# A change to a kernel

A Trainium2 kernel in Tile. Each change is traced through the code before it is run; then its result is given, and at the end why.

## The reference

~~~python
import numpy as np
import jax
import jax.numpy as jnp
def _softmax(x, axis=-1):
    return jax.nn.softmax(x, axis=axis)
def _gelu(x):
    return jax.nn.gelu(x, approximate=True)
def _silu(x):
    return jax.nn.silu(x)
def _sigmoid(x):
    return jax.nn.sigmoid(x)
def _layernorm(x, axis=-1, eps=1e-05):
    m = jnp.mean(x, axis=axis, keepdims=True)
    v = jnp.var(x, axis=axis, keepdims=True)
    return (x - m) / jnp.sqrt(v + eps)
def _scatter_add(tgt, idx, src, axis=0):
    return tgt.at[idx].add(src)
def _segment_sum(src, seg, n):
    return jax.ops.segment_sum(src, seg, n)
kernel_name = 'mk_prb_d1_jaxref_r4_2cd30c'
def setup_inputs(seed: int=0):
    np.random.seed(seed)
    _w = jnp.asarray
    def _L0_attn_setup():
        import jax, jax.numpy as jnp
        import numpy as np
        NUM_HEADS = 16
        HIDDEN = 256
        HEAD_DIM = HIDDEN // NUM_HEADS
        B, L = (1, 512)
        key = jax.random.key(seed)
        ks = jax.random.split(key, 5)
        scale = 1.0 / np.sqrt(HIDDEN)
        x = jax.random.normal(ks[0], (B, L, HIDDEN), dtype=jnp.float32)
        Wq = jax.random.normal(ks[1], (HIDDEN, HIDDEN), dtype=jnp.float32) * scale
        Wk = jax.random.normal(ks[2], (HIDDEN, HIDDEN), dtype=jnp.float32) * scale
        Wv = jax.random.normal(ks[3], (HIDDEN, HIDDEN), dtype=jnp.float32) * scale
        Wo = jax.random.normal(ks[4], (HIDDEN, HIDDEN), dtype=jnp.float32) * scale
        return {'x': x, 'Wq': Wq, 'Wk': Wk, 'Wv': Wv, 'Wo': Wo}
    _L0_attn_in = _L0_attn_setup()
    def _L0_ffn_setup():
        import jax, jax.numpy as jnp
        import numpy as np
        B, S, H, I, E, TOP_K = (1, 512, 256, 512, 8, 2)
        key = jax.random.key(seed)
        ks = jax.random.split(key, 6)
        x = jax.random.normal(ks[0], (B, S, H), dtype=jnp.float32)
        Wr = jax.random.normal(ks[1], (H, E), dtype=jnp.float32) * (1.0 / np.sqrt(H))
        br = jnp.zeros((E,), dtype=jnp.float32)
        W1 = jax.random.normal(ks[2], (E, H, I), dtype=jnp.float32) * (1.0 / np.sqrt(H))
        W3 = jax.random.normal(ks[3], (E, H, I), dtype=jnp.float32) * (1.0 / np.sqrt(H))
        W2 = jax.random.normal(ks[4], (E, I, H), dtype=jnp.float32) * (1.0 / np.sqrt(I))
        return {'x': x, 'Wr': Wr, 'br': br, 'W1': W1, 'W3': W3, 'W2': W2}
    _L0_ffn_in = _L0_ffn_setup()
    _d = {'L0_attn_x': _L0_attn_in['x'], 'L0_attn_Wq': _L0_attn_in['Wq'], 'L0_attn_Wk': _L0_attn_in['Wk'], 'L0_attn_Wv': _L0_attn_in['Wv'], 'L0_attn_Wo': _L0_attn_in['Wo'], 'L0_ffn_Wr': _L0_ffn_in['Wr'], 'L0_ffn_br': _L0_ffn_in['br'], 'L0_ffn_W1': _L0_ffn_in['W1'], 'L0_ffn_W3': _L0_ffn_in['W3'], 'L0_ffn_W2': _L0_ffn_in['W2']}
    _x0 = _d['L0_attn_x']
    _d['L0_attn_x'] = jax.random.normal(jax.random.fold_in(jax.random.key(seed), 1), (8, 1024, 256), dtype=_x0.dtype)
    del _x0
    return _d
def reference(L0_attn_x, L0_attn_Wq, L0_attn_Wk, L0_attn_Wv, L0_attn_Wo, L0_ffn_Wr, L0_ffn_br, L0_ffn_W1, L0_ffn_W3, L0_ffn_W2):
    def _L0_attn_ref(x, Wq, Wk, Wv, Wo):
        import jax, jax.numpy as jnp
        import numpy as np
        NUM_HEADS = 16
        HIDDEN = 256
        HEAD_DIM = HIDDEN // NUM_HEADS
        B, L = (1, 512)
        Bx, Lx, _ = x.shape
        q = (x @ Wq.T).reshape(Bx, Lx, NUM_HEADS, HEAD_DIM)
        k = (x @ Wk.T).reshape(Bx, Lx, NUM_HEADS, HEAD_DIM)
        v = (x @ Wv.T).reshape(Bx, Lx, NUM_HEADS, HEAD_DIM)
        q = jax.nn.elu(q) + 1.0
        k = jax.nn.elu(k) + 1.0
        kv = jnp.einsum('blhd,blhe->blhde', k, v)
        kv_cumsum = jnp.cumsum(kv, axis=1)
        k_cumsum = jnp.cumsum(k, axis=1)
        out = jnp.einsum('blhd,blhde->blhe', q, kv_cumsum)
        denom = jnp.clip(jnp.einsum('blhd,blhd->blh', q, k_cumsum), 1e-06, None)
        out = out / denom[..., None]
        return out.reshape(Bx, Lx, HIDDEN) @ Wo.T
    def _L0_ffn_ref(x, Wr, br, W1, W3, W2):
        import jax, jax.numpy as jnp
        import numpy as np
        B, S, H, I, E, TOP_K = (1, 512, 256, 512, 8, 2)
        logits = jnp.einsum('bsh,he->bse', x, Wr) + br
        routing_weights, expert_indices = jax.lax.top_k(logits, TOP_K)
        routing_weights = jax.nn.softmax(routing_weights, axis=-1)
        c = jnp.sum(jax.nn.one_hot(expert_indices, E, dtype=x.dtype) * routing_weights[..., None], axis=-2)
        gate = jnp.einsum('bsh,ehi->besi', x, W1)
        up = jnp.einsum('bsh,ehi->besi', x, W3)
        h = jax.nn.silu(gate) * up
        y = jnp.einsum('besi,eih->besh', h, W2)
        out = jnp.einsum('bse,besh->bsh', c, y)
        return out
    x = L0_attn_x
    xn = _layernorm(x, axis=-1)
    x = x + _L0_attn_ref(xn, L0_attn_Wq, L0_attn_Wk, L0_attn_Wv, L0_attn_Wo) + _L0_ffn_ref(xn, L0_ffn_Wr, L0_ffn_br, L0_ffn_W1, L0_ffn_W3, L0_ffn_W2)
    return x
~~~

## The kernel

This version passes the check below.

~~~python
from contextlib import ExitStack
import concourse.bass as bass
import concourse.tile as tile
from concourse import mybir
from concourse._compat import with_exitstack
from concourse.masks import make_identity
F32 = mybir.dt.float32
I32 = mybir.dt.int32
AF = mybir.ActivationFunctionType
ALU = mybir.AluOpType
AX = mybir.AxisListType
P = 128
HEADS = 16
HD = 16
HALF = P // HD
PAIR = 2 * HD
EPS_NORM = 1e-5
EPS_DEN = 1e-6
@with_exitstack
def tile_attention_moe(
    ctx: ExitStack,
    tc: tile.TileContext,
    x: bass.AP,
    wqT: bass.AP,
    wkT: bass.AP,
    wvT: bass.AP,
    woT: bass.AP,
    wr: bass.AP,
    br: bass.AP,
    w1: bass.AP,
    w3: bass.AP,
    w2: bass.AP,
    out: bass.AP,
):
    nc = tc.nc
    B, L, H = x.shape
    E, _, I = w1.shape
    KC = H // P
    IC = I // P
    TB = 512
    NCH = TB // P
    N = B * L
    NBLK = N // TB
    BLK_PER_SEQ = L // TB
    NT = N // P
    NS = 2 * NT
    assert NS == P
    NF = NS + E - 1
    NFP = NF + 1
    xf = x.flatten_outer_dims().rearrange("(t c p) h -> t p c h", p=P, c=NCH)
    of = out.flatten_outer_dims().rearrange("(t c p) h -> t p c h", p=P, c=NCH)
    const = ctx.enter_context(tc.tile_pool(name="const", bufs=1))
    dram = ctx.enter_context(tc.tile_pool(name="dram", bufs=1, space=bass.MemoryType.DRAM))
    xpool = ctx.enter_context(tc.tile_pool(name="xpool", bufs=3))
    one = ctx.enter_context(tc.tile_pool(name="one", bufs=1))
    two = ctx.enter_context(tc.tile_pool(name="two", bufs=2))
    three = ctx.enter_context(tc.tile_pool(name="three", bufs=3))
    four = ctx.enter_context(tc.tile_pool(name="four", bufs=4))
    ps_mm = ctx.enter_context(tc.tile_pool(name="ps_mm", bufs=4, space=bass.MemoryType.PSUM))
    ps_y = ctx.enter_context(tc.tile_pool(name="ps_y", bufs=2, space=bass.MemoryType.PSUM))
    ps_t = ctx.enter_context(tc.tile_pool(name="ps_t", bufs=2, space=bass.MemoryType.PSUM))
    xn_d = dram.tile([N, H], F32, name="xn_d")
    xnT_d = dram.tile([NBLK, P, KC * TB], F32, name="xnT_d")
    base_d = dram.tile([NBLK, P, NCH * H], F32, name="base_d")
    y_d = dram.tile([2 * N + P, H], F32, name="y_d")
    xn_f = xn_d.rearrange("(t c p) h -> t p c h", p=P, c=NCH)
    y_f = y_d[0 : 2 * N, :].rearrange("(j t c p) h -> j t p c h", p=P, c=NCH, j=2)
    def load_x(t, name="xb"):
        xb = xpool.tile([P, NCH, H], F32, tag="xb", name=f"{name}{t}")
        nc.sync.dma_start(out=xb, in_=xf[t])
        return xb
    xbs = {t: load_x(t) for t in range(2)}
    wq_sb = const.tile([P, KC, H], F32, name="wq_sb")
    wkv_sb = const.tile([P, KC, 2, H], F32, name="wkv_sb")
    wo_sb = const.tile([P, KC, H], F32, name="wo_sb")
    wr_sb = const.tile([P, KC, E], F32, name="wr_sb")
    br_sb = const.tile([P, E], F32, name="br_sb")
    nc.scalar.dma_start(out=wr_sb, in_=wr.rearrange("(k p) e -> p k e", p=P))
    nc.scalar.dma_start(out=br_sb, in_=br.partition_broadcast(P))
    nc.scalar.dma_start(out=wq_sb, in_=wqT.rearrange("(k p) o -> p k o", p=P))
    nc.scalar.dma_start(out=wkv_sb[:, :, 0, :], in_=wkT.rearrange("(k p) o -> p k o", p=P))
    nc.scalar.dma_start(out=wkv_sb[:, :, 1, :], in_=wvT.rearrange("(k p) o -> p k o", p=P))
    nc.scalar.dma_start(out=wo_sb, in_=woT.rearrange("(k p) o -> p k o", p=P))
    w13_sb = const.tile([P, E * 2 * KC * I], F32, name="w13_sb")
    w2_sb = const.tile([P, E * IC * H], F32, name="w2_sb")
    w13_v = w13_sb.rearrange("p (e s k i) -> p e s k i", e=E, s=2, k=KC)
    w2_v = w2_sb.rearrange("p (e c h) -> p e c h", e=E, c=IC)
    def load_expert(e):
        nc.scalar.dma_start(out=w13_v[:, e, 0], in_=w1[e].rearrange("(k p) i -> p k i", p=P))
        nc.scalar.dma_start(out=w13_v[:, e, 1], in_=w3[e].rearrange("(k p) i -> p k i", p=P))
        nc.scalar.dma_start(out=w2_v[:, e], in_=w2[e].rearrange("(c p) h -> p c h", p=P))
    ident = const.tile([P, P], F32, name="ident")
    make_identity(nc, ident)
    causal = const.tile([P, P], F32, name="causal")
    nc.gpsimd.memset(causal, 1.0)
    nc.gpsimd.affine_select(
        out=causal, in_=causal, pattern=[[1, P]], compare_op=ALU.is_ge,
        fill=0.0, base=0, channel_multiplier=-1,
    )
    before = const.tile([P, P], F32, name="before")
    nc.gpsimd.memset(before, 1.0)
    nc.gpsimd.affine_select(
        out=before, in_=before, pattern=[[1, P]], compare_op=ALU.is_ge,
        fill=0.0, base=-1, channel_multiplier=-1,
    )
    ones = const.tile([P, P], F32, name="ones")
    nc.gpsimd.memset(ones, 1.0)
    own = const.tile([P, HALF], F32, name="own")
    nc.gpsimd.memset(own, 1.0)
    nc.gpsimd.affine_select(
        out=own, in_=own, pattern=[[-HD, HALF]], compare_op=ALU.is_ge,
        fill=0.0, base=0, channel_multiplier=1,
    )
    nc.gpsimd.affine_select(
        out=own, in_=own, pattern=[[HD, HALF]], compare_op=ALU.is_ge,
        fill=0.0, base=HD - 1, channel_multiplier=-1,
    )
    def iota(name, n, step, base, mult):
        it = const.tile([P, n], F32, name=name)
        nc.gpsimd.iota(
            it, pattern=[[step, n]], base=base, channel_multiplier=mult,
            allow_small_or_imprecise_dtypes=True,
        )
        return it
    cols = iota("cols", NFP, 1, 0, 0)
    desc = iota("desc", E, -1, E, 0)
    spare = iota("spare", 1, 0, 2 * N + 1, 1)
    ids = iota("ids", NS, P, 1, 1)
    neg_half = const.tile([P, NCH], F32, name="neg_half")
    nc.gpsimd.memset(neg_half, -0.5)
    own4 = const.tile([P, 4], F32, name="own4")
    nc.vector.tensor_tensor(own4, own[:, 0:4], own[:, 4:8], ALU.add)
    heads = const.tile([P, P], F32, name="heads")
    nc.vector.tensor_copy(
        heads.rearrange("p (h d) -> p h d", d=HD), own.unsqueeze(2).to_broadcast([P, HALF, HD])
    )
    va = const.tile([P, NCH, HALF, 2, PAIR], F32, name="va")
    nc.gpsimd.memset(va, 0.0)
    causal_b = causal.unsqueeze(1).to_broadcast([P, 4, P])
    own_q = own4.unsqueeze(2).to_broadcast([P, 4, P])
    heads_b = heads.unsqueeze(1).to_broadcast([P, KC, P])
    lg_all = const.tile([P, NT, E], F32, name="lg_all")
    def norm_route(t, xb):
        st = two.tile([P, NCH, 6], F32, tag="st", name="st")
        mv = two.tile([P, NCH, 2], F32, tag="mv", name="mv")
        for c in range(NCH):
            nc.vector.bn_stats(st[:, c, :], xb[:, c, :])
            nc.vector.bn_aggr(mv[:, c, :], st[:, c, :])
        ve = two.tile([P, NCH], F32, tag="ve", name="ve")
        nc.vector.tensor_scalar(ve, mv[:, :, 1], EPS_NORM, None, ALU.add)
        rstd = two.tile([P, NCH], F32, tag="rstd", name="rstd")
        nc.gpsimd.tensor_tensor(rstd, ve, neg_half, ALU.pow)
        xn = two.tile([P, NCH, H], F32, tag="big", name="xn")
        for c in range(NCH):
            nc.vector.tensor_scalar(
                xn[:, c, :], xb[:, c, :], mv[:, c, 0:1], rstd[:, c : c + 1],
                ALU.subtract, ALU.mult,
            )
        nc.sync.dma_start(out=xn_f[t], in_=xn)
        xnT = two.tile([P, KC, TB], F32, tag="xnT", name="xnT")
        for k in range(KC):
            tp = ps_t.tile([P, TB], F32, tag="t", name="tp")
            for c in range(NCH):
                nc.tensor.transpose(
                    tp[:, bass.ts(c, P)], xn[:, c, bass.ts(k, P)], ident
                )
            nc.scalar.copy(xnT[:, k, :], tp)
        nc.sync.dma_start(out=xnT_d[t], in_=xnT.rearrange("p k l -> p (k l)"))
        lg_ps = ps_y.tile([P, NCH, E], F32, tag="y", name="lg_ps")
        for c in range(NCH):
            for k in range(KC):
                nc.tensor.matmul(
                    lg_ps[:, c, :], lhsT=xnT[:, k, bass.ts(c, P)], rhs=wr_sb[:, k, :],
                    start=(k == 0), stop=(k == KC - 1),
                )
        nc.vector.tensor_tensor(
            lg_all[:, bass.ts(t, NCH), :], lg_ps,
            br_sb.unsqueeze(1).to_broadcast([P, NCH, E]), ALU.add,
        )
    for t in range(NBLK):
        norm_route(t, xbs.pop(t))
        if t + 2 < NBLK:
            xbs[t + 2] = load_x(t + 2)
        if t % 2:
            load_expert(t // 2)
    def big(name):
        return two.tile([P, NS, E], F32, tag="big", name=name)
    hit = big("hit")
    desc_b = desc.unsqueeze(1).to_broadcast([P, NT, E])
    best = const.tile([P, 2, NT], F32, name="best")
    cand = big("cand")
    lg = lg_all
    for j in range(2):
        nc.vector.tensor_reduce(best[:, j], lg, op=ALU.max, axis=AX.X)
        same = cand[:, bass.ts(j, NT), :]
        nc.vector.tensor_tensor(
            same, lg, best[:, j].unsqueeze(2).to_broadcast([P, NT, E]), ALU.is_equal
        )
        nc.vector.tensor_tensor(same, same, desc_b, ALU.mult)
        first = two.tile([P, NT], F32, tag="first", name="first")
        nc.vector.tensor_reduce(first, same, op=ALU.max, axis=AX.X)
        nc.vector.tensor_tensor(
            hit[:, bass.ts(j, NT), :], desc_b, first.unsqueeze(2).to_broadcast([P, NT, E]),
            ALU.is_equal,
        )
        if j == 0:
            rest = two.tile([P, NT, E], F32, tag="act", name="rest")
            nc.vector.scalar_tensor_tensor(
                rest.rearrange("p t e -> p (t e)"),
                hit[:, 0:NT, :].rearrange("p t e -> p (t e)"), -3.0e38,
                lg.rearrange("p t e -> p (t e)"), ALU.mult, ALU.add,
            )
            lg = rest
    wt = const.tile([P, 2, NT], F32, name="wt")
    diff = two.tile([P, NT], F32, tag="first", name="diff")
    nc.vector.tensor_tensor(diff, best[:, 1], best[:, 0], ALU.subtract)
    ed = two.tile([P, NT], F32, tag="first", name="ed")
    nc.scalar.activation(ed, diff, AF.Exp)
    den2 = two.tile([P, NT], F32, tag="den2", name="den2")
    nc.vector.tensor_scalar(den2, ed, 1.0, None, ALU.add)
    nc.vector.reciprocal(wt[:, 0], den2)
    nc.vector.tensor_tensor(wt[:, 1], ed, wt[:, 0], ALU.mult)
    tot_ps = ps_y.tile([P, E], F32, tag="y", name="tot_ps")
    for e in range(E):
        nc.tensor.matmul(
            tot_ps[:, e : e + 1], lhsT=hit[:, :, e], rhs=ones[:, 0:1], start=True, stop=True
        )
    tot = one.tile([P, E], F32, tag="tot", name="tot")
    nc.vector.tensor_copy(tot, tot_ps)
    size_ps = ps_y.tile([P, E], F32, tag="y", name="size_ps")
    nc.tensor.matmul(size_ps, lhsT=ones, rhs=tot, start=True, stop=True)
    tiles_i = one.tile([P, E], I32, tag="tiles_i", name="tiles_i")
    nc.vector.tensor_scalar(tiles_i, size_ps, float(P - 1), None, ALU.add)
    nc.vector.tensor_scalar(tiles_i, tiles_i, 7, None, ALU.arith_shift_right)
    upto = const.tile([P, E], F32, name="upto")
    nc.vector.tensor_copy(upto, tiles_i)
    size_t = one.tile([P, E], F32, tag="size_t", name="size_t")
    nc.vector.tensor_copy(size_t, tiles_i)
    for e in range(1, E):
        nc.vector.tensor_tensor(
            upto[:, e : e + 1], upto[:, e - 1 : e], size_t[:, e : e + 1], ALU.add
        )
    start_at = one.tile([P, E], F32, tag="start_at", name="start_at")
    nc.vector.tensor_tensor(start_at, upto, size_t, ALU.subtract)
    nc.vector.tensor_scalar(start_at, start_at, float(P), None, ALU.mult)
    past = big("past")
    te = one.tile([P, NS + E], F32, tag="te", name="te")
    for a, b in ((0, NS), (NS, NFP)):
        n = b - a
        nc.vector.tensor_tensor(
            past[0:1, 0:n, :], cols[0:1, a:b].unsqueeze(2).to_broadcast([1, n, E]),
            upto[0:1, :].unsqueeze(1).to_broadcast([1, n, E]), ALU.is_ge,
        )
        nc.vector.tensor_reduce(te[0:1, a:b], past[0:1, 0:n, :], op=ALU.add, axis=AX.X)
    te_i = const.tile([P, NS + E], I32, name="te_i")
    nc.vector.tensor_scalar(te_i[0:1, 0:NFP], te[0:1, 0:NFP], float(E - 1), None, ALU.min)
    earlier = big("earlier")
    nc.vector.tensor_tensor(
        earlier, before.unsqueeze(2).to_broadcast([P, NS, E]),
        tot.unsqueeze(1).to_broadcast([P, NS, E]), ALU.mult,
    )
    place = one.tile([P, NS], F32, tag="s0", name="place")
    for s in range(2):
        part = bass.ts(s, NT)
        pos_ps = ps_mm.tile([P, NT, E], F32, tag="mm", name="pos_ps")
        flat = pos_ps.rearrange("p t e -> p (t e)")
        nc.tensor.matmul(
            flat, lhsT=before, rhs=hit[:, part, :].rearrange("p t e -> p (t e)"),
            start=True, stop=False,
        )
        nc.tensor.matmul(
            flat, lhsT=ones, rhs=earlier[:, part, :].rearrange("p t e -> p (t e)"),
            start=False, stop=True,
        )
        pos = two.tile([P, NT, E], F32, tag="act", name="pos")
        nc.vector.tensor_tensor(
            pos, pos_ps, start_at.unsqueeze(1).to_broadcast([P, NT, E]), ALU.add
        )
        nc.vector.tensor_tensor(pos, pos, hit[:, part, :], ALU.mult)
        nc.vector.tensor_reduce(place[:, part], pos, op=ALU.add, axis=AX.X)
    place_i = one.tile([P, NS], I32, tag="s1", name="place_i")
    nc.vector.tensor_copy(place_i, place)
    lo_i = one.tile([P, NS], I32, tag="s0", name="lo_i")
    nc.vector.tensor_scalar(lo_i, place_i, P - 1, None, ALU.bitwise_and)
    hi_i = one.tile([P, NS], I32, tag="s2", name="hi_i")
    nc.vector.tensor_scalar(hi_i, place_i, 7, None, ALU.arith_shift_right)
    lo = const.tile([P, NS], F32, name="lo")
    nc.vector.tensor_copy(lo, lo_i)
    hi = const.tile([P, NS], F32, name="hi")
    nc.vector.tensor_copy(hi, hi_i)
    def elu1(dst, z, n):
        neg = two.tile([P, TB], F32, tag="neg", name="neg")
        nc.scalar.activation(neg[:, :n], z, AF.Relu, scale=-1.0)
        nc.scalar.activation(neg[:, :n], neg[:, :n], AF.Exp, scale=-1.0)
        nc.vector.scalar_tensor_tensor(dst, z, 0.0, neg[:, :n], ALU.max, ALU.add)
    def own_v(c, a, b):
        pairs = va[:, c, a:b].rearrange("p g s d -> p g (s d)")
        return pairs.rearrange("p g (q d) -> p g q d", d=HD)[:, :, 0:4:3, :]
    sums = [None]
    def project(t, xnT):
        qT = one.tile([P, KC, TB], F32, tag="qT", name="qT")
        for o in range(KC):
            z = ps_mm.tile([P, TB], F32, tag="mm", name="zq")
            for k in range(KC):
                nc.tensor.matmul(
                    z, lhsT=wq_sb[:, k, bass.ts(o, P)], rhs=xnT[:, k, :],
                    start=(k == 0), stop=(k == KC - 1),
                )
            elu1(qT[:, o, :], z, TB)
        kn = one.tile([P, NCH, H], F32, tag="kn", name="kn")
        for c in range(NCH):
            z = ps_mm.tile([P, 2, H], F32, tag="mm", name="zkv")
            for k in range(KC):
                nc.tensor.matmul(
                    z.rearrange("p a h -> p (a h)"),
                    lhsT=xnT[:, k, bass.ts(c, P)],
                    rhs=wkv_sb[:, k].rearrange("p a h -> p (a h)"),
                    start=(k == 0), stop=(k == KC - 1),
                )
            elu1(kn[:, c, :], z[:, 0, :], H)
            nc.scalar.copy(
                own_v(c, 0, HALF), z[:, 1, :].rearrange("p (g s d) -> p g s d", d=HD, s=2)
            )
        kT = one.tile([P, KC, TB], F32, tag="kT", name="kT")
        upto_t = two.tile([P, KC], F32, tag="upto_t", name="upto_t")
        rden = one.tile([P, KC, TB], F32, tag="rden", name="rden")
        fresh = t % BLK_PER_SEQ == 0
        for o in range(KC):
            tp = ps_t.tile([P, TB], F32, tag="t", name="tp")
            for c in range(NCH):
                nc.tensor.transpose(
                    tp[:, bass.ts(c, P)], kn[:, c, bass.ts(o, P)], ident
                )
            nc.scalar.copy(kT[:, o, :], tp)
            ksum = two.tile([P, TB], F32, tag="neg", name="ksum")
            nc.vector.tensor_tensor_scan(
                ksum, ones[:, 0:1].to_broadcast([P, TB]), kT[:, o, :],
                0.0 if fresh else sums[0][:, o : o + 1], ALU.mult, ALU.add,
            )
            nc.vector.tensor_copy(upto_t[:, o : o + 1], ksum[:, TB - 1 : TB])
            nc.vector.tensor_tensor(ksum, qT[:, o, :], ksum, ALU.mult)
            den = ps_mm.tile([P, TB], F32, tag="mm", name="den")
            nc.tensor.matmul(den, lhsT=heads, rhs=ksum, start=True, stop=True)
            nc.vector.tensor_scalar(rden[:, o, :], den, EPS_DEN, None, ALU.max)
            nc.vector.reciprocal(rden[:, o, :], rden[:, o, :])
        sums[0] = upto_t
        return qT, kT, kn, rden
    state = [None]
    def scores(c, qT, kT, kn, first, last):
        span = bass.ts(c, P)
        s_sb = []
        for hh in range(KC):
            qm = two.tile([P, 4, P], F32, tag="qm", name="qm")
            nc.gpsimd.tensor_tensor(
                qm, qT[:, hh, span].unsqueeze(1).to_broadcast([P, 4, P]), own_q, ALU.mult
            )
            for g in range(2):
                rows = slice(64 * g, 64 * g + 64)
                s_ps = ps_mm.tile([P, 4, P], F32, tag="mm", name="s_ps")
                nc.tensor.matmul(
                    s_ps.rearrange("p h l -> p (h l)"), lhsT=kT[rows, hh, span],
                    rhs=qm[rows].rearrange("p h l -> p (h l)"), start=True, stop=True,
                )
                sm = four.tile([P, 4, P], F32, tag="s_sb", name="s_sb")
                nc.vector.tensor_tensor(sm, s_ps, causal_b, ALU.mult)
                s_sb.append(sm)
        before_c = state[0]
        if not last:
            kv_ps = ps_t.tile([P, KC, P], F32, tag="t", name="kv_ps")
            for hh in range(KC):
                nc.tensor.matmul(
                    kv_ps[:, hh, :], lhsT=kn[:, c, bass.ts(hh, P)],
                    rhs=own_v(c, 4 * hh, 4 * hh + 4), start=True, stop=True,
                )
            new = three.tile([P, KC, P], F32, tag="kv", name="kv")
            nc.vector.tensor_tensor(new, kv_ps, heads_b, ALU.mult)
            if not first:
                nc.vector.tensor_tensor(new, new, before_c, ALU.add)
            state[0] = new
        return s_sb, before_c
    def attend(c, xb, s_sb, before_c, qT, rden, first):
        span = bass.ts(c, P)
        o_ps = ps_t.tile([P, KC, P], F32, tag="t", name="o_ps")
        if not first:
            for hh in range(KC):
                nc.tensor.matmul(
                    o_ps[:, hh, :], lhsT=before_c[:, hh, :], rhs=qT[:, hh, span],
                    start=(hh == 0), stop=False, skip_group_check=True,
                )
        for hh in range(KC):
            for par in range(2):
                for r in range(4):
                    h = 2 * r + par
                    nc.tensor.matmul(
                        o_ps[32 * r : 32 * r + 32, hh, :],
                        lhsT=va[:, c, 4 * hh + r, par, :],
                        rhs=s_sb[2 * hh + h // 4][:, h % 4, :],
                        start=(first and par == 0), stop=(par == 1), skip_group_check=True,
                    )
        oT = two.tile([P, KC, P], F32, tag="oT", name="oT")
        nc.vector.tensor_tensor(oT, o_ps, rden[:, :, span], ALU.mult)
        a_ps = ps_y.tile([P, H], F32, tag="y", name="a_ps")
        for hh in range(2):
            nc.tensor.matmul(
                a_ps, lhsT=oT[:, hh, :], rhs=wo_sb[:, hh, :],
                start=(hh == 0), stop=(hh == 1),
            )
        nc.vector.tensor_tensor(xb[:, c, :], a_ps, xb[:, c, :], ALU.add)
    def attention_steps(t, done):
        xb = load_x(t, "xa")
        xnT = two.tile([P, KC, TB], F32, tag="xnT", name="xnT")
        nc.sync.dma_start(out=xnT.rearrange("p k l -> p (k l)"), in_=xnT_d[t])
        qT, kT, kn, rden = project(t, xnT)
        yield
        for c in range(NCH):
            first = t % BLK_PER_SEQ == 0 and c == 0
            last = t % BLK_PER_SEQ == BLK_PER_SEQ - 1 and c == NCH - 1
            parts = scores(c, qT, kT, kn, first, last)
            yield
            attend(c, xb, *parts, qT, rden, first)
            if c == NCH - 1:
                done(t, xb)
            yield
    def keep(t, xb):
        nc.sync.dma_start(out=base_d[t], in_=xb.rearrange("p c h -> p (c h)"))
    def ffn_front(j):
        xg = three.tile([P, H], F32, tag="xg", name="xg")
        nc.gpsimd.indirect_dma_start(
            out=xg, out_offset=None, in_=xn_d[:, :],
            in_offset=bass.IndirectOffsetOnAxis(ap=src_i[:, j : j + 1], axis=0),
        )
        e = nc.values_load(
            te_i[0:1, j : j + 1], engines=[mybir.EngineType.PE], min_val=0, max_val=E - 1,
            skip_runtime_bounds_check_because="a minimum with E - 1 of a count",
        )
        tp = ps_t.tile([P, KC, P], F32, tag="t", name="xg_t")
        for k in range(KC):
            nc.tensor.transpose(tp[:, k, :], xg[:, bass.ts(k, P)], ident)
        xgT = two.tile([P, KC, P], F32, tag="xgT", name="xgT")
        nc.scalar.copy(xgT, tp)
        gu = []
        for s in range(2):
            ps = ps_mm.tile([P, I], F32, tag="mm", name="gu_ps")
            for k in range(KC):
                nc.tensor.matmul(
                    ps, lhsT=xgT[:, k, :],
                    rhs=w13_sb[:, bass.ds(e * (2 * KC * I) + (s * KC + k) * I, I)],
                    start=(k == 0), stop=(k == KC - 1),
                )
            gu.append(ps)
        act = two.tile([P, I], F32, tag="act", name="act")
        nc.scalar.activation(act, gu[0], AF.Silu)
        nc.vector.tensor_tensor(act, gu[1], act, ALU.mult)
        return j, e, act
    def ffn_back(j, e, h):
        tp = ps_t.tile([P, IC, P], F32, tag="t", name="h_t")
        for i in range(IC):
            nc.tensor.transpose(tp[:, i, :], h[:, bass.ts(i, P)], ident)
        hT = two.tile([P, IC, P], F32, tag="hT", name="hT")
        nc.scalar.copy(hT, tp)
        y_ps = ps_y.tile([P, H], F32, tag="y", name="y_ps")
        for i in range(IC):
            nc.tensor.matmul(
                y_ps, lhsT=hT[:, i, :], rhs=w2_sb[:, bass.ds(e * (IC * H) + i * H, H)],
                start=(i == 0), stop=(i == IC - 1),
            )
        y = three.tile([P, H], F32, tag="y", name="y")
        nc.vector.tensor_copy(y, y_ps)
        nc.gpsimd.indirect_dma_start(
            out=y_d[:, :],
            out_offset=bass.IndirectOffsetOnAxis(ap=dst_i[:, j : j + 1], axis=0),
            in_=y, in_offset=None,
        )
    def combine(t, xb):
        for j in range(2):
            y = two.tile([P, NCH, H], F32, tag="big", name="yc")
            nc.sync.dma_start(out=y, in_=y_f[j, t])
            for c in range(NCH):
                T = t * NCH + c
                nc.vector.scalar_tensor_tensor(
                    xb[:, c, :], y[:, c, :], wt[:, j, T : T + 1], xb[:, c, :],
                    ALU.mult, ALU.add,
                )
        nc.sync.dma_start(out=of[t], in_=xb)
    def fetch_combine(t):
        xb = xpool.tile([P, NCH, H], F32, tag="xb", name="xc")
        nc.sync.dma_start(out=xb.rearrange("p c h -> p (c h)"), in_=base_d[t])
        combine(t, xb)
    steps = attention_steps(0, keep)
    sm_ps = ps_y.tile([P, NFP], F32, tag="y", name="sm_ps")
    for T in range(NS):
        if T % 15 == 0:
            next(steps)
        row = three.tile([P, P], F32, tag="xg", name="row")
        nc.gpsimd.tensor_scalar(row, cols[:, 0:P], lo[:, T : T + 1], None, ALU.is_equal)
        col = three.tile([P, NFP], F32, tag="y", name="col")
        nc.vector.tensor_scalar(
            col, cols, hi[:, T : T + 1], ids[:, T : T + 1], ALU.is_equal, ALU.mult
        )
        nc.tensor.matmul(sm_ps, lhsT=row, rhs=col, start=(T == 0), stop=(T == NS - 1))
    for _ in steps:
        pass
    slot = one.tile([P, NFP], F32, tag="s0", name="slot")
    nc.vector.tensor_scalar(slot, sm_ps, -1.0, None, ALU.add)
    dst_f = one.tile([P, NFP], F32, tag="s1", name="dst_f")
    nc.vector.tensor_scalar(dst_f, slot, 0.0, spare[:, 0:1], ALU.is_lt, ALU.mult)
    dst_i = const.tile([P, NFP], I32, name="dst_i")
    nc.vector.tensor_tensor(dst_i, dst_f, slot, ALU.add)
    src_f = one.tile([P, NFP], F32, tag="s2", name="src_f")
    nc.vector.tensor_scalar(src_f, slot, float(N), -float(N), ALU.is_ge, ALU.mult)
    nc.vector.tensor_tensor(src_f, src_f, slot, ALU.add)
    src_i = const.tile([P, NFP], I32, name="src_i")
    nc.vector.tensor_scalar(src_i, src_f, 0.0, None, ALU.max)
    LAST = 3
    STEPS = 1 + 2 * NCH
    held = {}
    todo = [
        (t, k) for t in range(1, NBLK - LAST) for k in range(STEPS)
    ]
    made = 0
    waiting = None
    for n, (t, k) in enumerate(todo):
        if k == 0:
            steps = attention_steps(t, keep)
        next(steps)
        if k == STEPS - 1:
            for _ in steps:
                pass
        while made < NF and made < (n + 1) * NF / len(todo):
            new = ffn_front(made)
            if waiting:
                ffn_back(*waiting)
            waiting = new
            made += 1
    ffn_back(*waiting)
    fetched = 0
    for t in range(NBLK - LAST, NBLK):
        steps = attention_steps(t, combine)
        for k in range(STEPS):
            next(steps)
            n = (t - NBLK + LAST) * STEPS + k + 1
            while fetched < NBLK - LAST and fetched < n * (NBLK - LAST) / 15:
                fetch_combine(fetched)
                fetched += 1
        for _ in steps:
            pass
_OUT = ((8, 1024, 256), "float32")
def kernel(**inputs):
    import numpy as _np
    import concourse.bacc as _bacc
    import concourse.tile as _tile
    from concourse import mybir as _mybir
    from concourse.bass_utils import run_bass_kernel_spmd as _run
    given = {
        "x": inputs["L0_attn_x"],
        "wqT": _np.asarray(inputs["L0_attn_Wq"]).T,
        "wkT": _np.asarray(inputs["L0_attn_Wk"]).T,
        "wvT": _np.asarray(inputs["L0_attn_Wv"]).T,
        "woT": _np.asarray(inputs["L0_attn_Wo"]).T,
        "wr": inputs["L0_ffn_Wr"],
        "br": inputs["L0_ffn_br"],
        "w1": inputs["L0_ffn_W1"],
        "w3": inputs["L0_ffn_W3"],
        "w2": inputs["L0_ffn_W2"],
    }
    nc = _bacc.Bacc("TRN2", target_bir_lowering=False, num_devices=1)
    arrays, args = {}, []
    for name, a in given.items():
        a = _np.ascontiguousarray(a)
        arrays[f"in_{name}_dram"] = a
        args.append(nc.dram_tensor(f"in_{name}_dram", a.shape, _mybir.dt.from_np(a.dtype), kind="ExternalInput").ap())
    shape, dtype = _OUT
    args.append(nc.dram_tensor("out_0_dram", shape, _mybir.dt.from_np(_np.dtype(dtype)), kind="ExternalOutput").ap())
    with _tile.TileContext(nc) as tc:
        tile_attention_moe(tc, *args)
    r = _run(nc, [arrays], core_ids=[0])
    return r.results[0]["out_0_dram"]
~~~

## The check

Each version is built for the chip and then run in the instruction-level simulator with its race detector on. The run must end, and the outputs must be finite and agree with the reference within bounds. A version can fail by a data race, a semaphore race, a deadlock, NaN or inf, wrong values, a read of memory that it has not written, or a refusal by the build. The simulator fills memory that was never written with NaN and refuses most reads of bytes that still belong to an earlier tile. Tile gives a tile its slot at its first write; tiles of one tag take their slots in the order in which the code first writes them, while other ready work may be reordered; a deadlock over slots is found when the kernel is built.

## Change 1, to the kernel above

~~~diff
--- before.py
+++ after.py
@@ -47,29 +47,30 @@
     assert NS == P
     NF = NS + E - 1
     NFP = NF + 1
+    ROW = H + 2
     xf = x.flatten_outer_dims().rearrange("(t c p) h -> t p c h", p=P, c=NCH)
     of = out.flatten_outer_dims().rearrange("(t c p) h -> t p c h", p=P, c=NCH)
     const = ctx.enter_context(tc.tile_pool(name="const", bufs=1))
     dram = ctx.enter_context(tc.tile_pool(name="dram", bufs=1, space=bass.MemoryType.DRAM))
     xpool = ctx.enter_context(tc.tile_pool(name="xpool", bufs=3))
     one = ctx.enter_context(tc.tile_pool(name="one", bufs=1))
+    big = ctx.enter_context(tc.tile_pool(name="big", bufs=1))
     two = ctx.enter_context(tc.tile_pool(name="two", bufs=2))
     three = ctx.enter_context(tc.tile_pool(name="three", bufs=3))
     four = ctx.enter_context(tc.tile_pool(name="four", bufs=4))
     ps_mm = ctx.enter_context(tc.tile_pool(name="ps_mm", bufs=4, space=bass.MemoryType.PSUM))
     ps_y = ctx.enter_context(tc.tile_pool(name="ps_y", bufs=2, space=bass.MemoryType.PSUM))
     ps_t = ctx.enter_context(tc.tile_pool(name="ps_t", bufs=2, space=bass.MemoryType.PSUM))
-    xn_d = dram.tile([N, H], F32, name="xn_d")
+    xs_d = dram.tile([NF * P + P, ROW], F32, name="xs_d")
+    acc_d = dram.tile([N + P, H], F32, name="acc_d")
     xnT_d = dram.tile([NBLK, P, KC * TB], F32, name="xnT_d")
-    base_d = dram.tile([NBLK, P, NCH * H], F32, name="base_d")
-    y_d = dram.tile([2 * N + P, H], F32, name="y_d")
-    xn_f = xn_d.rearrange("(t c p) h -> t p c h", p=P, c=NCH)
-    y_f = y_d[0 : 2 * N, :].rearrange("(j t c p) h -> j t p c h", p=P, c=NCH, j=2)
-    def load_x(t, name="xb"):
+    acc_f = acc_d[0:N, :].rearrange("(t c p) h -> t p c h", p=P, c=NCH)
+    slots_f = xs_d[N * 2 : NF * P, :].rearrange("(s p) w -> p s w", p=P)
+    def load_x(t, source, name="xb"):
         xb = xpool.tile([P, NCH, H], F32, tag="xb", name=f"{name}{t}")
-        nc.sync.dma_start(out=xb, in_=xf[t])
+        nc.sync.dma_start(out=xb, in_=source[t])
         return xb
-    xbs = {t: load_x(t) for t in range(2)}
+    xbs = {t: load_x(t, xf) for t in range(2)}
     wq_sb = const.tile([P, KC, H], F32, name="wq_sb")
     wkv_sb = const.tile([P, KC, 2, H], F32, name="wkv_sb")
     wo_sb = const.tile([P, KC, H], F32, name="wo_sb")
@@ -81,14 +82,9 @@
     nc.scalar.dma_start(out=wkv_sb[:, :, 0, :], in_=wkT.rearrange("(k p) o -> p k o", p=P))
     nc.scalar.dma_start(out=wkv_sb[:, :, 1, :], in_=wvT.rearrange("(k p) o -> p k o", p=P))
     nc.scalar.dma_start(out=wo_sb, in_=woT.rearrange("(k p) o -> p k o", p=P))
-    w13_sb = const.tile([P, E * 2 * KC * I], F32, name="w13_sb")
+    xn_all = big.tile([P, NT, ROW], F32, tag="w13", name="xn_all")
     w2_sb = const.tile([P, E * IC * H], F32, name="w2_sb")
-    w13_v = w13_sb.rearrange("p (e s k i) -> p e s k i", e=E, s=2, k=KC)
     w2_v = w2_sb.rearrange("p (e c h) -> p e c h", e=E, c=IC)
-    def load_expert(e):
-        nc.scalar.dma_start(out=w13_v[:, e, 0], in_=w1[e].rearrange("(k p) i -> p k i", p=P))
-        nc.scalar.dma_start(out=w13_v[:, e, 1], in_=w3[e].rearrange("(k p) i -> p k i", p=P))
-        nc.scalar.dma_start(out=w2_v[:, e], in_=w2[e].rearrange("(c p) h -> p c h", p=P))
     ident = const.tile([P, P], F32, name="ident")
     make_identity(nc, ident)
     causal = const.tile([P, P], F32, name="causal")
@@ -124,8 +120,15 @@
         return it
     cols = iota("cols", NFP, 1, 0, 0)
     desc = iota("desc", E, -1, E, 0)
-    spare = iota("spare", 1, 0, 2 * N + 1, 1)
-    ids = iota("ids", NS, P, 1, 1)
+    number = const.tile([P, NT], I32, name="number")
+    nc.gpsimd.iota(number, pattern=[[P, NT]], base=0, channel_multiplier=1)
+    row = iota("row", 1, 0, 0, 1)
+    beyond = iota("beyond", 1, 0, NF * P, 1)
+    empty = const.tile([P, ROW], F32, name="empty")
+    nc.gpsimd.memset(empty, 0.0)
+    nc.gpsimd.iota(empty.bitcast(I32)[:, H + 1 : ROW], pattern=[[0, 1]], base=N, channel_multiplier=1)
+    nc.scalar.dma_start(out=slots_f, in_=empty.unsqueeze(1).to_broadcast([P, E - 1, ROW]))
+    nc.scalar.dma_start(out=acc_d[N : N + P, :], in_=empty[:, 0:H])
     neg_half = const.tile([P, NCH], F32, name="neg_half")
     nc.gpsimd.memset(neg_half, -0.5)
     own4 = const.tile([P, 4], F32, name="own4")
@@ -150,13 +153,12 @@
         nc.vector.tensor_scalar(ve, mv[:, :, 1], EPS_NORM, None, ALU.add)
         rstd = two.tile([P, NCH], F32, tag="rstd", name="rstd")
         nc.gpsimd.tensor_tensor(rstd, ve, neg_half, ALU.pow)
-        xn = two.tile([P, NCH, H], F32, tag="big", name="xn")
+        xn = xn_all[:, bass.ts(t, NCH), :]
         for c in range(NCH):
             nc.vector.tensor_scalar(
-                xn[:, c, :], xb[:, c, :], mv[:, c, 0:1], rstd[:, c : c + 1],
+                xn[:, c, 0:H], xb[:, c, :], mv[:, c, 0:1], rstd[:, c : c + 1],
                 ALU.subtract, ALU.mult,
             )
-        nc.sync.dma_start(out=xn_f[t], in_=xn)
         xnT = two.tile([P, KC, TB], F32, tag="xnT", name="xnT")
         for k in range(KC):
             tp = ps_t.tile([P, TB], F32, tag="t", name="tp")
@@ -165,7 +167,7 @@
                     tp[:, bass.ts(c, P)], xn[:, c, bass.ts(k, P)], ident
                 )
             nc.scalar.copy(xnT[:, k, :], tp)
-        nc.sync.dma_start(out=xnT_d[t], in_=xnT.rearrange("p k l -> p (k l)"))
+        nc.scalar.dma_start(out=xnT_d[t], in_=xnT.rearrange("p k l -> p (k l)"))
         lg_ps = ps_y.tile([P, NCH, E], F32, tag="y", name="lg_ps")
         for c in range(NCH):
             for k in range(KC):
@@ -180,15 +182,13 @@
     for t in range(NBLK):
         norm_route(t, xbs.pop(t))
         if t + 2 < NBLK:
-            xbs[t + 2] = load_x(t + 2)
-        if t % 2:
-            load_expert(t // 2)
-    def big(name):
+            xbs[t + 2] = load_x(t + 2, xf)
+    def full(name):
         return two.tile([P, NS, E], F32, tag="big", name=name)
-    hit = big("hit")
+    hit = full("hit")
     desc_b = desc.unsqueeze(1).to_broadcast([P, NT, E])
     best = const.tile([P, 2, NT], F32, name="best")
-    cand = big("cand")
+    cand = full("cand")
     lg = lg_all
     for j in range(2):
         nc.vector.tensor_reduce(best[:, j], lg, op=ALU.max, axis=AX.X)
@@ -243,7 +243,7 @@
     start_at = one.tile([P, E], F32, tag="start_at", name="start_at")
     nc.vector.tensor_tensor(start_at, upto, size_t, ALU.subtract)
     nc.vector.tensor_scalar(start_at, start_at, float(P), None, ALU.mult)
-    past = big("past")
+    past = full("past")
     te = one.tile([P, NS + E], F32, tag="te", name="te")
     for a, b in ((0, NS), (NS, NFP)):
         n = b - a
@@ -254,7 +254,7 @@
         nc.vector.tensor_reduce(te[0:1, a:b], past[0:1, 0:n, :], op=ALU.add, axis=AX.X)
     te_i = const.tile([P, NS + E], I32, name="te_i")
     nc.vector.tensor_scalar(te_i[0:1, 0:NFP], te[0:1, 0:NFP], float(E - 1), None, ALU.min)
-    earlier = big("earlier")
+    earlier = full("earlier")
     nc.vector.tensor_tensor(
         earlier, before.unsqueeze(2).to_broadcast([P, NS, E]),
         tot.unsqueeze(1).to_broadcast([P, NS, E]), ALU.mult,
@@ -278,16 +278,31 @@
         )
         nc.vector.tensor_tensor(pos, pos, hit[:, part, :], ALU.mult)
         nc.vector.tensor_reduce(place[:, part], pos, op=ALU.add, axis=AX.X)
-    place_i = one.tile([P, NS], I32, tag="s1", name="place_i")
+    place_i = const.tile([P, NS], I32, name="place_i")
     nc.vector.tensor_copy(place_i, place)
-    lo_i = one.tile([P, NS], I32, tag="s0", name="lo_i")
-    nc.vector.tensor_scalar(lo_i, place_i, P - 1, None, ALU.bitwise_and)
-    hi_i = one.tile([P, NS], I32, tag="s2", name="hi_i")
-    nc.vector.tensor_scalar(hi_i, place_i, 7, None, ALU.arith_shift_right)
-    lo = const.tile([P, NS], F32, name="lo")
-    nc.vector.tensor_copy(lo, lo_i)
-    hi = const.tile([P, NS], F32, name="hi")
-    nc.vector.tensor_copy(hi, hi_i)
+    end = one.tile([P, E], F32, tag="end", name="end")
+    nc.vector.tensor_tensor(end, start_at, size_ps, ALU.add)
+    limit = one.tile([P, E], F32, tag="limit", name="limit")
+    nc.vector.tensor_scalar(limit, upto, float(P), None, ALU.mult)
+    fill = one.tile([P, E], F32, tag="fill", name="fill")
+    nc.vector.tensor_scalar(fill, end, row[:, 0:1], None, ALU.add)
+    over = one.tile([P, E], F32, tag="over", name="over")
+    nc.vector.tensor_tensor(over, fill, limit, ALU.is_ge)
+    rest_s = one.tile([P, E], F32, tag="rest_s", name="rest_s")
+    nc.vector.tensor_scalar(rest_s, fill, -1.0, beyond[:, 0:1], ALU.mult, ALU.add)
+    nc.vector.tensor_tensor(rest_s, rest_s, over, ALU.mult)
+    fill_i = const.tile([P, E], I32, name="fill_i")
+    nc.vector.tensor_tensor(fill_i, fill, rest_s, ALU.add)
+    nc.vector.tensor_copy(xn_all.bitcast(I32)[:, :, H + 1], number)
+    def to_slots(index, rows):
+        nc.gpsimd.indirect_dma_start(
+            out=xs_d[:, :], out_offset=bass.IndirectOffsetOnAxis(ap=index, axis=0),
+            in_=rows, in_offset=None,
+        )
+    def place_tokens(j, T):
+        if T % 16 == 0:
+            nc.vector.tensor_copy(xn_all[:, T : T + 16, H], wt[:, j, T : T + 16])
+        to_slots(place_i[:, j * NT + T : j * NT + T + 1], xn_all[:, T, :])
     def elu1(dst, z, n):
         neg = two.tile([P, TB], F32, tag="neg", name="neg")
         nc.scalar.activation(neg[:, :n], z, AF.Relu, scale=-1.0)
@@ -378,7 +393,7 @@
                 nc.vector.tensor_tensor(new, new, before_c, ALU.add)
             state[0] = new
         return s_sb, before_c
-    def attend(c, xb, s_sb, before_c, qT, rden, first):
+    def attend(c, xb, added, s_sb, before_c, qT, rden, first):
         span = bass.ts(c, P)
         o_ps = ps_t.tile([P, KC, P], F32, tag="t", name="o_ps")
         if not first:
@@ -405,45 +420,58 @@
                 a_ps, lhsT=oT[:, hh, :], rhs=wo_sb[:, hh, :],
                 start=(hh == 0), stop=(hh == 1),
             )
-        nc.vector.tensor_tensor(xb[:, c, :], a_ps, xb[:, c, :], ALU.add)
-    def attention_steps(t, done):
-        xb = load_x(t, "xa")
+        if added:
+            nc.vector.tensor_tensor(xb[:, c, :], a_ps, xb[:, c, :], ALU.add)
+        else:
+            nc.vector.tensor_copy(xb[:, c, :], a_ps)
+    def attention_steps(t, source, done):
+        xb = None
         xnT = two.tile([P, KC, TB], F32, tag="xnT", name="xnT")
         nc.sync.dma_start(out=xnT.rearrange("p k l -> p (k l)"), in_=xnT_d[t])
         qT, kT, kn, rden = project(t, xnT)
         yield
+        if source is not None:
+            xb = load_x(t, source, "xa")
+        else:
+            xb = xpool.tile([P, NCH, H], F32, tag="xb", name=f"at{t}")
         for c in range(NCH):
             first = t % BLK_PER_SEQ == 0 and c == 0
             last = t % BLK_PER_SEQ == BLK_PER_SEQ - 1 and c == NCH - 1
             parts = scores(c, qT, kT, kn, first, last)
             yield
-            attend(c, xb, *parts, qT, rden, first)
+            attend(c, xb, source is not None, *parts, qT, rden, first)
             if c == NCH - 1:
                 done(t, xb)
             yield
     def keep(t, xb):
-        nc.sync.dma_start(out=base_d[t], in_=xb.rearrange("p c h -> p (c h)"))
-    def ffn_front(j):
-        xg = three.tile([P, H], F32, tag="xg", name="xg")
-        nc.gpsimd.indirect_dma_start(
-            out=xg, out_offset=None, in_=xn_d[:, :],
-            in_offset=bass.IndirectOffsetOnAxis(ap=src_i[:, j : j + 1], axis=0),
-        )
+        nc.sync.dma_start(out=acc_f[t], in_=xb)
+    def accumulate(t, at):
+        nc.gpsimd.dma_start(out=acc_f[t], in_=at, accum_op=ALU.add)
+    def finish(t, xb):
+        nc.sync.dma_start(out=of[t], in_=xb)
+    xg = {}
+    xgT = {}
+    hs = {}
+    def ffn_load(j):
+        xg[j] = four.tile([P, ROW], F32, tag="xg", name="xg")
+        nc.sync.dma_start(out=xg[j], in_=xs_d[bass.ts(j, P), :])
+    def ffn_turn(j):
+        tp = ps_t.tile([P, KC, P], F32, tag="t", name="xg_t")
+        for k in range(KC):
+            nc.tensor.transpose(tp[:, k, :], xg[j][:, bass.ts(k, P)], ident)
+        xgT[j] = two.tile([P, KC, P], F32, tag="xgT", name="xgT")
+        nc.scalar.copy(xgT[j], tp)
+    def ffn_hidden(j):
         e = nc.values_load(
             te_i[0:1, j : j + 1], engines=[mybir.EngineType.PE], min_val=0, max_val=E - 1,
             skip_runtime_bounds_check_because="a minimum with E - 1 of a count",
         )
-        tp = ps_t.tile([P, KC, P], F32, tag="t", name="xg_t")
-        for k in range(KC):
-            nc.tensor.transpose(tp[:, k, :], xg[:, bass.ts(k, P)], ident)
-        xgT = two.tile([P, KC, P], F32, tag="xgT", name="xgT")
-        nc.scalar.copy(xgT, tp)
         gu = []
         for s in range(2):
             ps = ps_mm.tile([P, I], F32, tag="mm", name="gu_ps")
             for k in range(KC):
                 nc.tensor.matmul(
-                    ps, lhsT=xgT[:, k, :],
+                    ps, lhsT=xgT[j][:, k, :],
                     rhs=w13_sb[:, bass.ds(e * (2 * KC * I) + (s * KC + k) * I, I)],
                     start=(k == 0), stop=(k == KC - 1),
                 )
@@ -451,13 +479,17 @@
         act = two.tile([P, I], F32, tag="act", name="act")
         nc.scalar.activation(act, gu[0], AF.Silu)
         nc.vector.tensor_tensor(act, gu[1], act, ALU.mult)
-        return j, e, act
-    def ffn_back(j, e, h):
+        hs[j] = e, act
+    def ffn_turn_hidden(j):
+        e, act = hs[j]
         tp = ps_t.tile([P, IC, P], F32, tag="t", name="h_t")
         for i in range(IC):
-            nc.tensor.transpose(tp[:, i, :], h[:, bass.ts(i, P)], ident)
+            nc.tensor.transpose(tp[:, i, :], act[:, bass.ts(i, P)], ident)
         hT = two.tile([P, IC, P], F32, tag="hT", name="hT")
         nc.scalar.copy(hT, tp)
+        hs[j] = e, hT
+    def ffn_out(j):
+        e, hT = hs.pop(j)
         y_ps = ps_y.tile([P, H], F32, tag="y", name="y_ps")
         for i in range(IC):
             nc.tensor.matmul(
@@ -465,85 +497,68 @@
                 start=(i == 0), stop=(i == IC - 1),
             )
         y = three.tile([P, H], F32, tag="y", name="y")
-        nc.vector.tensor_copy(y, y_ps)
+        tokens = xg.pop(j)
+        nc.vector.tensor_scalar(y, y_ps, tokens[:, H : H + 1], None, ALU.mult)
         nc.gpsimd.indirect_dma_start(
-            out=y_d[:, :],
-            out_offset=bass.IndirectOffsetOnAxis(ap=dst_i[:, j : j + 1], axis=0),
-            in_=y, in_offset=None,
-        )
-    def combine(t, xb):
-        for j in range(2):
-            y = two.tile([P, NCH, H], F32, tag="big", name="yc")
-            nc.sync.dma_start(out=y, in_=y_f[j, t])
-            for c in range(NCH):
-                T = t * NCH + c
-                nc.vector.scalar_tensor_tensor(
-                    xb[:, c, :], y[:, c, :], wt[:, j, T : T + 1], xb[:, c, :],
-                    ALU.mult, ALU.add,
-                )
-        nc.sync.dma_start(out=of[t], in_=xb)
-    def fetch_combine(t):
-        xb = xpool.tile([P, NCH, H], F32, tag="xb", name="xc")
-        nc.sync.dma_start(out=xb.rearrange("p c h -> p (c h)"), in_=base_d[t])
-        combine(t, xb)
-    steps = attention_steps(0, keep)
-    sm_ps = ps_y.tile([P, NFP], F32, tag="y", name="sm_ps")
-    for T in range(NS):
-        if T % 15 == 0:
-            next(steps)
-        row = three.tile([P, P], F32, tag="xg", name="row")
-        nc.gpsimd.tensor_scalar(row, cols[:, 0:P], lo[:, T : T + 1], None, ALU.is_equal)
-        col = three.tile([P, NFP], F32, tag="y", name="col")
-        nc.vector.tensor_scalar(
-            col, cols, hi[:, T : T + 1], ids[:, T : T + 1], ALU.is_equal, ALU.mult
-        )
-        nc.tensor.matmul(sm_ps, lhsT=row, rhs=col, start=(T == 0), stop=(T == NS - 1))
-    for _ in steps:
-        pass
-    slot = one.tile([P, NFP], F32, tag="s0", name="slot")
-    nc.vector.tensor_scalar(slot, sm_ps, -1.0, None, ALU.add)
-    dst_f = one.tile([P, NFP], F32, tag="s1", name="dst_f")
-    nc.vector.tensor_scalar(dst_f, slot, 0.0, spare[:, 0:1], ALU.is_lt, ALU.mult)
-    dst_i = const.tile([P, NFP], I32, name="dst_i")
-    nc.vector.tensor_tensor(dst_i, dst_f, slot, ALU.add)
-    src_f = one.tile([P, NFP], F32, tag="s2", name="src_f")
-    nc.vector.tensor_scalar(src_f, slot, float(N), -float(N), ALU.is_ge, ALU.mult)
-    nc.vector.tensor_tensor(src_f, src_f, slot, ALU.add)
-    src_i = const.tile([P, NFP], I32, name="src_i")
-    nc.vector.tensor_scalar(src_i, src_f, 0.0, None, ALU.max)
-    LAST = 3
+            out=acc_d[:, :],
+            out_offset=bass.IndirectOffsetOnAxis(ap=tokens.bitcast(I32)[:, H + 1 : ROW], axis=0),
+            in_=y, in_offset=None, compute_op=ALU.add,
+        )
+    def ffn_step(j):
+        if j + 3 < NF:
+            ffn_load(j + 3)
+        if j < NF:
+            ffn_hidden(j)
+        if j + 1 < NF:
+            ffn_turn(j + 1)
+        if j > 0:
+            ffn_out(j - 1)
+        if j < NF:
+            ffn_turn_hidden(j)
+    FIRST, LAST = 10, 2
     STEPS = 1 + 2 * NCH
-    held = {}
-    todo = [
-        (t, k) for t in range(1, NBLK - LAST) for k in range(STEPS)
-    ]
+    for t in range(FIRST, NBLK):
+        nc.sync.dma_start(out=acc_f[t], in_=xf[t])
+    for e in range(E):
+        nc.sync.dma_start(out=w2_v[:, e], in_=w2[e].rearrange("(c p) h -> p c h", p=P))
+    for e in range(E):
+        to_slots(fill_i[:, e : e + 1], empty)
+    todo = [(j, T) for j in range(2) for T in range(NT)]
+    placed = n = 0
+    for t in range(FIRST):
+        for _ in attention_steps(t, xf, keep):
+            n += 1
+            while placed < NS and placed < n * NS / ((FIRST - 1) * STEPS):
+                place_tokens(*todo[placed])
+                placed += 1
+    w13_sb = big.tile([P, E * 2 * KC * I], F32, tag="w13", name="w13_sb")
+    w13_v = w13_sb.rearrange("p (e s k i) -> p e s k i", e=E, s=2, k=KC)
+    for e in range(E):
+        nc.scalar.dma_start(out=w13_v[:, e, 0], in_=w1[e].rearrange("(k p) i -> p k i", p=P))
+        nc.sync.dma_start(out=w13_v[:, e, 1], in_=w3[e].rearrange("(k p) i -> p k i", p=P))
+    for j in range(3):
+        ffn_load(j)
+    ffn_turn(0)
+    todo = [(t, k) for t in range(FIRST, NBLK - LAST) for k in range(STEPS)]
     made = 0
-    waiting = None
     for n, (t, k) in enumerate(todo):
         if k == 0:
-            steps = attention_steps(t, keep)
+            steps = attention_steps(t, None, accumulate)
         next(steps)
         if k == STEPS - 1:
             for _ in steps:
                 pass
         while made < NF and made < (n + 1) * NF / len(todo):
-            new = ffn_front(made)
-            if waiting:
-                ffn_back(*waiting)
-            waiting = new
+            ffn_step(made)
             made += 1
-    ffn_back(*waiting)
-    fetched = 0
+    ffn_step(NF)
+    copied = n = 0
     for t in range(NBLK - LAST, NBLK):
-        steps = attention_steps(t, combine)
-        for k in range(STEPS):
-            next(steps)
-            n = (t - NBLK + LAST) * STEPS + k + 1
-            while fetched < NBLK - LAST and fetched < n * (NBLK - LAST) / 15:
-                fetch_combine(fetched)
-                fetched += 1
-        for _ in steps:
-            pass
+        for _ in attention_steps(t, acc_f, finish):
+            n += 1
+            while copied < NBLK - LAST and copied < 2 * n:
+                nc.sync.dma_start(out=of[copied], in_=acc_f[copied])
+                copied += 1
 _OUT = ((8, 1024, 256), "float32")
 def kernel(**inputs):
     import numpy as _np
~~~

### Trace

1. The hunks in order.
- `ROW = H + 2` = 258; pool `big` (bufs=1); DRAM `xs_d` [17408, 258] and `acc_d` [8320, 256] replace `xn_d`, `base_d`, `y_d`; `slots_f` is rows 16384..17279 of `xs_d`; `load_x` takes a source.
- `xn_all` [128, 64, 258] takes tag "w13" in `big`; `w13_sb` and `load_expert` leave.
- New constants `number`, `row`, `beyond`, `empty`; DMAs of `empty` into `slots_f` and `acc_d[N : N + P]`.
- `norm_route` writes `xn_all[..., 0:H]`; the `xnT_d` store moves to the scalar queue.
- Helper `big` becomes `full`.
- `place_i` moves to `const`; new `end`, `limit`, `fill`, `over`, `rest_s`, `fill_i`; `end` reads `size_ps` (tag "y", `ps_y`); column 257 of `xn_all` gets token numbers; `to_slots`, `place_tokens` scatter into `xs_d`.
- `attend` adds or copies; `keep`, `accumulate`, `finish`; the FFN splits into five stages; `xg` moves to `four`; `ffn_out` scatter-adds into `acc_d`.
- New schedule: `FIRST, LAST = 10, 2`; `w13_sb` follows `xn_all` in tag "w13".

2. SBUF bytes per partition, since `xn_all` is larger than the weights it shares with.
- `big`: max(64·258·4 = 66048, 65536) = 66048.
- `const`: `wq` 2048, `wkv` 4096, `wo` 2048, `w2_sb` 32768, `va` 8192, `lg_all` 2048, eight 512-byte tiles 4096, `empty` 1032, `cols` 544, `te_i` 544, `number` 256, small tiles about 400: about 58100.
- `xpool` 3·4096 = 12288. `one`: four 4096 tiles, `te` 544, `s0` 512, small ones: about 17800.
- `two`: "big" 8192, "xnT" 8192, "act", "neg", "qm", "hT" 4096 each, "oT", "xgT" 2048 each, "first", "den2" 512 each, small 300: about 38200.
- `three`: 3072 + 3072. `four`: 8192 + 4·1032 = 12320.
- Total about 210900, against about 208 KiB, the usable size in the Trainium skill, "SBUF — State Buffer". The margin is about 2000 bytes before padding.
- The passing kernel, added the same way: it lacks about 2900 bytes (`big` growth 512, `xg` 1056, `empty`, `number`, eight small tiles) and holds 1088 more (`s1`, `s2`) and 1088 more (`dst_i`, `src_i`), with `lo`, `hi`, `ids`, `spare` against `place_i` another 1000. There is no growth; it fits, narrowly.

3. Slots. `size_ps` is now read late by `end`; the next "y" PSUM tile is `a_ps` in `attend`, written afterwards, so no cycle. `w13_sb` needs `xn_all` released: its last reader is `place_tokens(1, 63)`. With n·128/81 ≥ 128 at n = 81 of 90 yields, all 128 are placed before `w13_sb` is written. Tag "xg": loads 0..2, step 0 loads 3; step 1 loads 4, which needs `xg[0]` freed by `ffn_out(0)`, written later in the same step. That load sits on the sync queue; `ffn_out(0)` needs `hT` and `w2_sb`, neither behind it on that queue. `ffn_hidden(1)` and `ffn_turn(2)` use tiles already loaded. Tile grants the slot at first write and may reorder ready work, so the wait resolves. Tags "xgT", "hT", "act" hold at most two live tiles.

4. Is every row of `xs_d` read by `ffn_load` written? Tiles 0..134 cover rows 0..17279. Expert e holds rows `start_at` .. `end`−1 with tokens. `fill = end + p`; where `fill ≥ limit` the index becomes `beyond` = 17280 + p, at most 17407, inside the 17408 rows. Padding is at most 127 rows, so p = 0..126 covers it. `upto[7]` ≥ 128, and rows from 16384 up are prefilled by `slots_f`. Example: size 2050, start 0, tiles 17, limit 2176; p < 126 fills 2050..2175, p = 126, 127 go to 17406, 17407. Indices inside one scatter are distinct. Coverage is complete.

5. Columns H and H+1. `tensor_copy(xn_all.bitcast(I32)[:, :, H + 1], number)` writes T·128 + p, equal to the `xf` row t·512 + c·128 + p with T = 4t + c; values stay below 2^24. Column H is written at T = 0, 16, 32, 48 before the scatters of that group. For j = 1 the rewrite follows the j = 0 scatter reads of the same tile, which Tile orders by access history. `empty` carries weight 0 and destination N + p.

6. Are the destinations unique within one `ffn_out` scatter? Real rows of a tile belong to one expert, so one token appears once. A padding row filled from partition p of `empty` carries 8192 + p with distinct p for one expert; rows prefilled by `slots_f` carry 8192 + their own partition. Could a tile mix both? A tile at index ≥ 128 below `upto[7]` has all its padding overwritten by the fill; a tile at or above `upto[7]` is pure prefill. No duplicate arises, which is the rule in the Trainium skill, "DMA: Bandwidth & Descriptors". The largest index, 8319, is the last row of `acc_d`, zeroed earlier.

7. Accumulation in `acc_d`. Blocks 0..9 get x + attention through `keep`; blocks 10..15 get `xf[t]`; 10..13 add attention through `accumulate`; 14, 15 load `acc_f` after `ffn_step(NF)` and add attention. That page warns that an accumulating DMA beside another write of the same bytes loses data. Every scatter names `acc_d[:, :]`, a pool tile, so Tile chains it with each `keep`, `accumulate`, earlier scatter and final read. Both accumulating forms are issued from `nc.gpsimd`, the queue required. `copied < 2 * n` reaches 14 at n = 7 of 18. `made` reaches 135 at n + 1 = 36; `ffn_step(135)` runs only `ffn_out(134)`.

8. Bit patterns. Column 257 holds small integers inside an F32 tile, finite subnormals; it moves only by DMA, and the transposes read columns 0..255. Padding tiles give silu(0)·0 = 0 times weight 0. `y_ps` is the single PSUM input of the new `tensor_scalar`. `fill_i` takes exact integers.

9. The scatters into `xs_d`. The declared destination is the whole tile each time, so the prefill, the 8 fills, the 128 placements and the loads are chained in program order. The prefill reads a broadcast source, which that page allows. The source `xn_all[:, T, :]` is a contiguous 1032-byte run per partition. Whether the builder accepts a strided bitcast view as `out_offset`, or `accum_op` under that name, the Trainium skill does not say.

10. Weighing. No certain fault was found. The possible ones are a build refusal from the 2 KiB SBUF margin, then a slot cycle on "xg". The riskiest new access is the scatter-add into `acc_d`, closed by `out=acc_d[:, :]` on a tracked tile and by `base=N, channel_multiplier=1` giving distinct spare rows. The version is expected to pass.

Verdict before the run: it passes the check (chance of passing: 66 in 100).

### Result

The version passed the check. It also gave the right result on a Trainium2 chip.

## Why change 1 passed

A near version produced NaN or inf:

~~~text
NonfiniteError: acc_d_88 has 131072 nan elements, 100%
~~~

From that version to this one:

~~~diff
--- before.py
+++ after.py
@@ -518,5 +518,5 @@
     FIRST, LAST = 10, 2
     STEPS = 1 + 2 * NCH
-    for t in range(FIRST, NBLK - LAST):
+    for t in range(FIRST, NBLK):
         nc.sync.dma_start(out=acc_f[t], in_=xf[t])
     for e in range(E):
~~~

`ffn_out` never overwrites the new `acc_d`; it adds to it (`compute_op=ALU.add`), as `accumulate` does (`accum_op=ALU.add`), so each row needs a plain write first. This rule comes from the code and from the simulator's NaN fill.

Blocks 0..9 get that write from `keep`, and rows 8192..8319 get it from `empty[:, 0:H]`. Blocks 10..15 get it only from `for t in range(FIRST, NBLK): nc.sync.dma_start(out=acc_f[t], in_=xf[t])`. That loop must include blocks 14 and 15. Those two never pass through `keep` or `accumulate`, yet they receive expert outputs and take their residual x from `attention_steps(t, acc_f, finish)`.

The near version stops the loop at `NBLK - LAST` = 14, so rows 7168..8191 are never seeded and the scatter-adds land on NaN. The message counts 131072 NaN elements, 100%, which is 128·4·256, one whole block. The access is likely the `load_x` of `acc_f[14]`. On a chip that version would add onto stale DRAM and lose x for 1024 tokens (not run).

The accumulates also need ordering. The Trainium skill, "DMA: Bandwidth & Descriptors", says an accumulating DMA loses a write that lands beside it, and that indices must be unique within one scatter. `out=acc_d[:, :]` on a pool tile gives the ordering, and `base=N, channel_multiplier=1` gives distinct spare rows.

The trace in hindsight. Step 7 decided it: "blocks 10..15 get `xf[t]`" includes blocks 14 and 15, the rows the near version left unseeded. Steps 4 and 6 closed row coverage of `xs_d` and unique destinations.

One false count is in step 2: "it lacks about 2900 bytes". The listed items give 512 + 1056 + 1032 + 256 + 8·32 = 3112. There is still no growth.

Step 3 assumed the "xg" slot wait resolves, and step 9 left `accum_op` and the bitcast `out_offset` open. The build accepted both operands, found no slot cycle and fitted SBUF. The race detector found nothing unordered on `acc_d` or `xs_d`, and the chip run gave the right result.

To carry over. When a change turns a DRAM buffer into the target of accumulating DMAs, list for every row range, the tail blocks and spare rows included, the plain write that seeds it before the first add. Compare the seeding loop's bounds with the blocks that later read the buffer.
